# A change to a kernel

A Trainium2 kernel in raw Bass. Each change is traced through the code before it is run; then its result is given, and at the end why.

## The inputs

From the reference program:

~~~python
kernel_name = 'mk_xattn_ffn_d2_seqx_r4_0da4d4'
~~~

The reference program's inputs, by name, type and shape:

~~~text
x: float32 [16, 112, 256]
ctx_1024: float32 [16, 375, 256]
L0_xattn_Wqkv: float32 [256, 768]
L0_xattn_bqkv: float32 [768]
L0_xattn_Wqkv_aux: float32 [256, 768]
L0_xattn_bqkv_aux: float32 [768]
L0_xattn_Wo: float32 [256, 256]
L0_xattn_bo: float32 [256]
L0_xattn_g: float32 [16]
L0_ffn_W1: float32 [8, 256, 512]
L0_ffn_b1: float32 [8, 512]
L0_ffn_W2: float32 [8, 512, 256]
L0_ffn_b2: float32 [8, 256]
L0_ffn_Wr: float32 [256, 8]
L0_ffn_br: float32 [8]
L1_xattn_Wk: float32 [256, 256]
L1_xattn_Wv: float32 [256, 256]
L1_xattn_bv: float32 [256]
L1_xattn_Wq: float32 [256, 256]
L1_xattn_bq: float32 [256]
L1_xattn_Wo: float32 [256, 256]
L1_xattn_bo: float32 [256]
L1_ffn_Wg: float32 [256, 16]
L1_ffn_w1: float32 [16, 256, 1024]
L1_ffn_w2: float32 [16, 1024, 256]
~~~

## The kernel

This version passes the check below. Parts that the changes do not touch are left out, as marked.

~~~python
import math
from contextlib import ExitStack
import concourse.bass as bass
from concourse import mybir
F32 = mybir.dt.float32
BF16 = mybir.dt.bfloat16
I32 = mybir.dt.int32
ALU = mybir.AluOpType
ACT = mybir.ActivationFunctionType
AX = mybir.AxisListType.X
B, T, D = 16, 112, 256
S = 375
H, DH = 16, 16
KC, NC = 125, 3
CHUNKS = ((0, 128), (128, 128), (256, S - 256))
KV = S + T
# ... lines 17 to 20 left out
QK = NT * DH
ROWS = QK + 6
HG = 4
P = 128
E0, F0 = 8, 512
ROW_TILES = B * T // P
TILES = ROW_TILES + E0 - 1
E1, F1 = 16, 1024
C1 = (B * T) // E1
N = B * T
REGION = N + P
ROW0 = D + 1
# ... lines 33 to 44 left out
        self.parity = c % 2
# ... lines 46 to 53 left out
    def count(self, per=1, plus=0):
        const = per * self.c + plus
        assert const > (0 if self.looped() else -1)
        return const if isinstance(self.i, int) else self.i * (self.unroll * per) + const
# ... lines 58 to 69 left out
def steps(engine, step, n, first, last, end, unroll=2):
# ... lines 71 to 85 left out
def program(nc, a, out):
    with ExitStack() as ctx:
        g = Shared()
        g.nc = nc
        def sb(name, shape, dt=F32, where=ctx):
            return where.enter_context(nc.sbuf_tensor(name, shape, dt))
        def sem(name):
            handle = nc.alloc_semaphore(name=name)
            if g.phase_sems is not None:
                g.phase_sems.append(handle)
            return handle
# ... lines 97 to 104 left out
        def dram(name, shape, dt=F32):
            return nc.dram_tensor(name, shape, dt, kind="Internal").ap()
        def keep_busy(to, times):
            for _ in range(times):
                nc.tensor.matmul(to[:, 0:P], g.ident[:, :], g.ident[:, :], start=True, stop=True)
        g.sb, g.sem, g.dram, g.keep_busy = sb, sem, dram, keep_busy
        g.psum = ctx.enter_context(nc.psum_tensor("psum", [P, 8, 512], F32))
        g.bank = [g.psum[:, k, :] for k in range(8)]
        g.xs = sb("xs", [T, B, D])
        g.ident = sb("ident", [P, P])
# ... lines 115 to 118 left out
        g.sorted0 = dram("sorted0", (E0 * REGION + P, ROW0))
        g.made0 = dram("made0", (N, D))
        g.sorted1 = dram("sorted1", (E1 * C1, ROW1))
        g.w_qk = sb("a1_w_qk", [P, 2, D])
        g.w_vo = sb("a1_w_vo", [P, 2, D])
        g.u = sb("a1_u", [P, 2])
        g.row = sb("a1_row", [T, D])
        g.wg = sb("a1_wg", [P, 2, E1])
        g.s_w0 = sem("experts0_loaded")
        g.s_w2 = sem("experts0_down_loaded")
        g.s_qk = sem("qk_loaded")
        g.s_vo = sem("vo_loaded")
        g.s_biases = sem("biases_loaded")
        g.s_b1 = sem("b1_loaded")
        g.s_b2 = sem("b2_loaded")
        g.s_zero = sem("sorted_cleared")
        g.acc = [sb(f"counts{p}", [T, E0], BF16) for p in range(2)]
        g.empty = sb("empty", [P, ROW0])
        g.made_first = g.empty[0:T, 0:D]
        g.s_made = [sem(f"made_loaded{p}") for p in range(2)]
        g.s_rows = [sem(f"rows_loaded{p}") for p in range(2)]
# ... lines 140 to 142 left out
        g.s_ring1 = [sem(f"w1_loaded{k}") for k in range(4)]
        g.s_ring2 = [sem(f"w2_loaded{k}") for k in range(4)]
# ... lines 145 to 150 stand in the diff
        g.x_first = [sb(f"e1_x_in{k}", [C1, ROW1]) for k in range(2)]
        phase(attention1, nc, a, out, g)
        phase(ffn1, nc, a, out, g)
def ffn0_views(g):
    k2 = F0 // P
    late = g.stacks[:, 1:3, :].rearrange("p s n -> p (s n)")
    g.w2 = late[:, 0:E0 * k2 * D].rearrange("p (e k d) -> p e k d", e=E0, k=k2)
    last = g.stacks[:, 0, :]
    at = 0
    def part(words, pattern=None, **sizes):
# ... lines 161 to 165 left out
    g.weights = {n: part(2 * D, "p (k d) -> p k d", k=2) for n in ("Wk", "Wv", "Wq", "Wo")}
    g.b2 = part(E0 * D, "p (e d) -> p e d", e=E0)
    g.b1_rows = part(P)[0:E0 * k2, :]
    g.bq, g.bv = part(2), part(2)
def attention0(nc, a, g_):
    sem, dram, psum, bank, xs, ident, ident16 = g_.sem, g_.dram, g_.psum, g_.bank, g_.xs, g_.ident, g_.ident16
    neg_half, eps = g_.neg_half, g_.eps
    with ExitStack() as phase:
        def sb(name, shape, dt=F32):
            return g_.sb(name, shape, dt, phase)
        taken = 0
        def early(shape, dt=F32):
# ... lines 178 to 186 left out
        w_x = early([P, 2, 3 * D])
        w_aux = early([P, 2, 2 * D])
        wo = sb("wo", [P, 2, D])
        w_p = early([P, 2, 3, 2, P])
# ... lines 191 to 206 left out
        k_rest = early([P, 2, KV])
# ... lines 208 to 222 left out
        mixed = sb("mixed", [P, 2, T])
        sides = normed[0:ROWS, :, :, :].rearrange("t g s d -> t (g s d)").bitcast(BF16)[:, 0:KV]
# ... lines 225 to 237 stand in the diff
        s_mr = [sem(f"max_ready{p}") for p in range(2)]
        block = phase.enter_context(nc.Block())
        @block.sync
        def _(sp):
            def load_context(n):
                rows = a["ctx_1024"][n.at()]
# ... lines 244 to 268 left out
                        sp.sem_inc(s["sp_turns"], 1)
# ... lines 270 to 283 left out
                    sp.sem_inc(s["sp_turns"], 1)
# ... lines 285 to 295 left out
            def load_later(b):
# ... lines 297 to 304 left out
                if b.c == B + 3:
                    sp.wait_ge(s["logits_mm"], 16 * B)
                    for n in ("Wq", "Wk", "Wo", "Wv"):
                        loaded = g_.s_qk if n in ("Wq", "Wk") else g_.s_vo
                        sp.dma_start(g_.weights[n], a["L1_xattn_" + n].rearrange("(k p) d -> p k d", p=P)).then_inc(loaded, 16)
                    for b_, n in ((g_.bq, "L1_xattn_bq"), (g_.bv, "L1_xattn_bv")):
                        for k in range(2):
# ... lines 312 to 317 stand in the diff
                step(b)
                load_later(b)
            unrolled_steps(sp, whole_step)
            for p in range(2):
                sp.wait_ge(s_spill[p], 16 * B // 2)
            sp.wait_ge(g_.s_w0, 16 * E0)
            sp.wait_ge(g_.s_zero, 16)
        @block.gpsimd
        def _(pool):
# ... lines 327 to 351 left out
            def add_c(b):
                pool.wait_ge(s["xn_ready"], b.count(1, 1))
                row = xs[:, b.at(), :].rearrange("t o d -> t (o d)")
                nc.gpsimd.tensor_tensor(row, row, c_wide[:, :], ALU.add).then_inc(s["xc_ready"], 1)
            def step(b):
# ... lines 357 to 364 left out
                if b.real():
                    for k, (rest, parts, need) in enumerate(((q_rest, q_parts, 5), (k_rest, k_parts, 6))):
                        pool.wait_ge(s["rest_done"], b.count(6, need))
                        pool.sem_inc(s["pool_turns"], 1)
                        nc.gpsimd.tensor_copy(parts[b.parity][:, 1, :, :], rest[:, :, :]).then_inc(s["mid_done"], 1)
# ... lines 370 to 375 stand in the diff
            r.scattered_all(pool)
        @block.scalar
        def _(act):
            act.dma_start(w_x[:, :, :], a["L0_xattn_Wqkv"].rearrange("(a p) n -> p a n", p=P)).then_inc(s["w_loaded"], 16)
            act.dma_start(w_aux[:, :, :], a["L0_xattn_Wqkv_aux"][:, D:3 * D].rearrange("(a p) n -> p a n", p=P)).then_inc(s["w_loaded"], 16)
            g_row = a["L0_xattn_g"].rearrange("(o h) -> o h", o=1)
            act.dma_start(g_wide[:, :], g_row.broadcast_to((P, H))).then_inc(s["out_loaded"], 16)
            for o, name in enumerate(("L0_xattn_bqkv", "L0_xattn_bqkv_aux")):
                row = a[name][2 * D:3 * D].rearrange("(o n) -> o n", o=1)
# ... lines 385 to 388 left out
            def load_rest():
# ... lines 390 to 392 left out
                for p in range(3):
                    wide = sides[QK:ROWS, :].rearrange("k (o n) -> k o n", o=1).broadcast_to((ROWS - QK, H, KV))
                    act.dma_start(k_stack[p][QK:ROWS, :, :], wide).then_inc(s["sides_ready"], 16)
            def mixed_out(n, u):
                act.wait_ge(s["mixed_mm"], n.count(2, u + 1))
# ... lines 398 to 403 stand in the diff
            def step(b):
                if (b - 3).real():
# ... lines 406 to 417 left out
                if b.real():
# ... lines 419 to 421 left out
                    nc.scalar.copy(xt[b.parity][:, :, :], bank[0][:, 0:2 * T].rearrange("p (a t) -> p a t", a=2)).then_inc(s["xt_ready"], 1)
                    act.wait_ge(s["ct_mm"], b.count(1, 1))
                    if (b - 2).real():
                        act.wait_ge(s_spill[b.parity], (b - 2).turn(16, 16))
                    for h in range(2):
# ... lines 427 to 432 stand in the diff
                    if (b - 3).real():
                        act.wait_ge(s_mr[(b - 3).parity], (b - 3).turn(16, 16))
                    nc.scalar.copy(mt[:, :], bank[3][0:QK, 256:256 + T // 2].bitcast(BF16)).then_inc(s["mt_ready"], 1)
                    act.wait_ge(s["mt_ready"], n.count(1, 1))
                    act.dma_start(q_stack[n.third][QK:ROWS, :, :], mt[:, :]).then_inc(s_mr[n.parity], 16)
                if (b - 1).real():
# ... lines 439 to 444 left out
                    nc.scalar.copy(v[n.parity][0:last_rows, 2, :, 0:DH],
                                   bank[1][0:last_rows, 0:D].rearrange("p (h d) -> p h d", h=H)).then_inc(s["v_ready"], 1)
                    nc.scalar.copy(v[n.parity][0:T, 3, :, 0:DH],
                                   bank[1][0:T, D:2 * D].rearrange("p (h d) -> p h d", h=H)).then_inc(s["v_ready"], 1)
# ... lines 449 to 454 stand in the diff
                    if not b.looped() and b.c == 0:
# ... lines 456 to 474 left out
        def _(dve):
# ... lines 476 to 481 left out
                dve.sem_inc(s["dve_turns"], 1)
# ... lines 483 to 501 left out
            def gates():
# ... lines 503 to 509 left out
                for o in range(2):
                    row = bv[o].rearrange("t (h d) -> t h d", h=H)
                    wide = gate[0:T, o, :].rearrange("t (h o) -> t h o", o=1).broadcast_to((T, H, DH))
# ... lines 513 to 519 left out
            def normalise(n, u):
# ... lines 521 to 523 left out
                dve.sem_inc(s["dve_turns"], 1)
# ... lines 525 to 527 left out
                nc.vector.tensor_tensor(normed[:, :, :, :].rearrange("t g s (j d) -> t (g s j) d", d=DH), turned[:, :, 0:DH],
                                        inv_sum[u][:, :].rearrange("t (k o) -> t k o", o=1).broadcast_to((T, H, DH)), ALU.mult).then_inc(s["scaled"], 1)
# ... lines 530 to 535 stand in the diff
            def rest_qk(b):
                for h in range(2):
                    for o, (rest, high) in enumerate(((k_rest[:, h, S:KV], k_parts[b.parity][:, 0, h, S:KV]), (q_rest[:, h, :], q_parts[b.parity][:, 0, h, :]))):
                        nc.vector.scalar_tensor_tensor(out=rest, in0=bank[2][:, (2 * h + o) * T:(2 * h + o + 1) * T],
                                                       scalar=bias_t[:, h, 1 - o:2 - o], in1=high,
                                                       op0=ALU.add, op1=ALU.subtract).then_inc(s["rest_done"], 1)
            def step(b):
# ... lines 543 to 588 left out
                if (b - 3).real():
                    n = b - 3
                    dve.wait_ge(s["wo_mm"], n.count(1, 1))
# ... lines 592 to 597 stand in the diff
                    dve.wait_ge(s["c_mm"], 1)
                    nc.vector.tensor_tensor(c_wide[:, :], bank[5][0:T, 0:D], c_wide[:, :], ALU.add).then_inc(s["c_ready"], 1)
            unrolled_steps(dve, step)
        @block.tensor
        def _(pe):
# ... lines 603 to 645 left out
            def logits(n, k):
# ... lines 647 to 652 left out
                for j in range(4):
                    h = 4 * g + j
                    first = h * KV + lo
                    wide = min(P, H * KV - first)
# ... lines 657 to 659 left out
            def values(n, k):
# ... lines 661 to 665 left out
                for j in range(4):
                    h = 4 * g + j
                    col = (2 * (g % 2) + o) * T
# ... lines 669 to 674 stand in the diff
                                               ident[0:keys, 0:keys])
# ... lines 676 to 681 left out
            def step(b):
# ... lines 683 to 786 left out
                if (b - 3).real():
# ... lines 788 to 792 left out
                        last = nc.tensor.matmul(bank[1][0:T, 0:D], mixed[:, h, :], wo[:, h, :], start=(h == 0), stop=(h == 1))
# ... lines 794 to 802 stand in the diff
        return g.sb(f"{tag}_{name}", shape, dt, phase)
    r = Shared()
    r.number = sb("number", [T, B])
    r.down = sb("down", [T, experts])
    r.before = sb("before", [T, T], BF16)
    r.ones = sb("ones", [T, T], BF16)
# ... lines 809 to 814 left out
    r.over = sb("over", [T, 1])
# ... lines 816 to 864 left out
    def count(pe, n):
        pe.wait_ge(s["chosen"], n.count(1, 1))
        if (n - 1).real():
            pe.wait_ge(s["placing"], (n - 1).count(PLACING, 2))
        nc.tensor.matmul(counts, r.before[:, :], r.onehot[:, :], start=True, stop=False)
        nc.tensor.matmul(counts, r.ones[:, :], acc[n.parity][:, :], start=False, stop=True).then_inc(s["counted"], 1)
    def place_rows(dve, n, limit=None):
        dve.wait_ge(s["counted"], n.count(1, 1))
        nc.vector.tensor_tensor(acc[1 - n.parity][:, :], acc[n.parity][:, :], r.onehot[:, :], ALU.add).then_inc(s["placing"], 1)
        nc.vector.tensor_tensor(r.mine[:, :], counts, r.onehot[:, :], ALU.mult).then_inc(s["placing"], 1)
        dve.wait_ge(s["placing"], n.count(PLACING, 2))
        nc.vector.tensor_reduce(r.place[:, :], r.mine[:, :], AX, ALU.add).then_inc(s["placing"], 1)
# ... lines 877 to 879 left out
            nc.vector.tensor_scalar(r.over[:, :], r.place[:, :], float(limit), float(experts * region), ALU.is_ge, ALU.mult).then_inc(s["over"], 1)
# ... lines 881 to 888 left out
        pool.sem_inc(s["pool_turns"], 1)
# ... lines 890 to 895 left out
    r.constants, r.choose, r.count, r.place_rows, r.place_done = constants, choose, count, place_rows, place_done
# ... lines 897 to 902 left out
    def sb(name, shape, dt=F32):
        return g.sb(f"r0_{name}", shape, dt, phase)
# ... lines 905 to 912 left out
    r.rows = [sb(f"rows{p}", [T, ROW0]) for p in range(2)]
    r.xt = sb("xt", [P, 2, T])
    r.own = s
    acc, width = g.acc, ROW0
# ... lines 917 to 922 left out
        dve.sem_inc(s["dve_turns"], 1)
        nc.vector.bn_stats(r.stat[:, :], xs[:, n.at(), :].rearrange("t o d -> t (o d)")).then_inc(s["stats"], 1)
        dve.wait_ge(s["stats"], n.count(1, 1))
        dve.sem_inc(s["dve_turns"], 1)
# ... lines 927 to 959 left out
def ffn0(nc, a, g):
# ... lines 961 to 1108 stand in the diff
            x_in = [tb(f"t0_in{k}", [P, ROW0]) for k in range(4)]
            index = [tb(f"t0_index{k}", [P, 1], I32) for k in range(4)]
            xt2 = [tb(f"t0_xt{p}", [P, 2, P]) for p in range(2)]
            w1_now = [tb(f"t0_w1_{p}", [P, 2, F0]) for p in range(2)]
            hid = [tb(f"t0_hid{p}", [P, K2, P]) for p in range(2)]
# ... lines 1114 to 1120 left out
            with block:
                @block.sync
                def _(sp):
                    def load(j):
                        at = sp.value_load(offset_i[0:1, j.at()], min_val=0, max_val=E0 * REGION)
                        if (j - 4).real():
                            sp.wait_ge(s["x_mm"], (j - 4).count(1, 1))
# ... lines 1128 to 1134 stand in the diff
                        places = g.sorted1[part * P:(part + 1) * P, :].rearrange("p (h n) -> p h n", h=2)
                        empty = g.empty[:, :].rearrange("p (o n) -> p o n", o=1).broadcast_to((P, 2, ROW0))
                        sp.dma_start(places, empty).then_inc(g.s_zero, 16)
# ... lines 1138 to 1151 left out
                def _(pool):
                    def step(j):
                        if j.real():
                            pool.wait_ge(s_in[j.quarter], j.turn(16, 16, 4))
                            pool.sem_inc(s["pool_turns"], 1)
                            if (j - 4).real():
                                pool.wait_ge(s_out[j.parity], (j - 4).turn(16, 16))
                                pool.sem_inc(s["pool_turns"], 1)
                            nc.gpsimd.tensor_copy(index[j.quarter][:, :], x_in[j.quarter][:, D:D + 1]).then_inc(s["index_ready"], 1)
                        if (j - 1).real():
                            n = j - 1
                            pool.wait_ge(s["index_ready"], n.count(1, 1))
                            pool.wait_ge(s["down_copy"], n.count(1, 1))
                            pool.sem_inc(s["pool_turns"], 1)
# ... lines 1166 to 1172 stand in the diff
                @block.scalar
                def _(act):
                    def copy_in(j):
                        act.wait_ge(s["x_mm"], j.count(1, 1))
# ... lines 1177 to 1183 stand in the diff
                            e = act.value_load(owner_i[0:1, j.at()], min_val=0, max_val=E0 - 1)
                            if (j - 2).real():
                                act.wait_ge(s["down"], (j - 2).count(1, 1))
                            for f in range(K2):
# ... lines 1188 to 1196 left out
                def _(dve):
                    def take_weights(j):
                        e = dve.value_load(owner_i[0:1, j.at()], min_val=0, max_val=E0 - 1)
# ... lines 1200 to 1206 stand in the diff
                            take_weights(j + 1)
                        if not j.looped() and j.c == 1:
# ... lines 1209 to 1219 left out
                def _(pe):
                    def transpose_in(j):
                        pe.wait_ge(s_in[j.quarter], j.turn(16, 16, 4))
                        if (j - 2).real():
                            pe.wait_ge(s["x_copy"], (j - 2).count(1, 1))
# ... lines 1225 to 1232 stand in the diff
                            pe.wait_ge(s["w1_taken"], j.count(1, 1))
                            if (j - 2).real():
                                pe.wait_ge(s["hid"], (j - 2).count(K2, K2))
                            for f in range(K2):
# ... lines 1237 to 1243 left out
                        if (j - 1).real():
                            n = j - 1
                            e = pe.value_load(owner_i[0:1, n.at()], min_val=0, max_val=E0 - 1)
                            pe.wait_ge(s["hid"], n.count(K2, K2))
                            if (n - 2).real():
                                pe.wait_ge(s["down_copy"], (n - 2).count(1, 1))
                            for f in range(K2):
                                last = nc.tensor.matmul(bank[6 + n.parity][:, 0:D], hid[n.parity][:, f, :],
# ... lines 1252 to 1258 stand in the diff
        def sb(name, shape, dt=F32):
            return g.sb("a1_" + name, shape, dt, phase)
        def pair(name, shape, dt=F32):
            return [sb(f"{name}{p}", shape, dt) for p in range(2)]
        def psem(name):
            return [g.sem(f"a1_{name}{p}") for p in range(2)]
        made = [g.made_first, sb("made1", [T, D])]
# ... lines 1266 to 1273 left out
        w_qk, w_vo, u, row, wg = g.w_qk, g.w_vo, g.u, g.row, g.wg
        neg_max, total, inverse = pair("neg_max", [T, 1]), pair("total", [T, 1]), pair("inverse", [T, 1])
# ... lines 1276 to 1281 left out
        acc = pair("acc", [T, E1], BF16)
        rows = pair("rows", [T, ROW1])
# ... lines 1284 to 1287 left out
        with block:
# ... lines 1289 to 1296 left out
                        sp.sem_inc(s["sp_turns"], 1)
# ... lines 1298 to 1306 left out
                            sp.sem_inc(s["sp_turns"], 1)
# ... lines 1308 to 1312 left out
                            sp.sem_inc(s["sp_turns"], 1)
# ... lines 1314 to 1316 left out
                        sp.sem_inc(s["sp_turns"], 1)
# ... lines 1318 to 1408 left out
                    dve.sem_inc(s["dve_turns"], 1)
# ... lines 1410 to 1423 left out
                    dve.sem_inc(s["dve_turns"], 1)
# ... lines 1425 to 1450 left out
                        dve.sem_inc(s["dve_turns"], 1)
# ... lines 1452 to 1468 left out
            def _(pe):
                def step(b):
# ... lines 1471 to 1538 left out
                    if (b - 3).real():
# ... lines 1540 to 1545 left out
                        for h in range(2):
                            last = nc.tensor.matmul(bank[7][0:T, n.rows(E1)], xt3[n.parity][:, h, :], minus_wg[:, h, :], start=(h == 0), stop=(h == 1))
# ... lines 1548 to 1554 stand in the diff
        src = a["L1_ffn_w1"][e.at()].rearrange("o (k p) f -> p (o k) f", p=P)
# ... lines 1556 to 1559 left out
def ffn1(nc, a, out, g):
    bank = g.bank
    KF = F1 // P
# ... lines 1563 to 1566 left out
    with ExitStack() as experts:
        def tb(name, shape, dt=F32):
# ... lines 1569 to 1571 left out
        xt, hid, y = tb("xt", [P, 2, C1]), tb("hid", [P, KF, C1]), tb("y", [C1, D])
        block = nc.Block()
        with block:
# ... lines 1575 to 1579 left out
                        sp.sem_inc(s["sp_turns"], 1)
                        sp.wait_ge(s["down_copy"], (e - 4).count(1, 1))
                        sp.sem_inc(s["sp_turns"], 1)
# ... lines 1583 to 1586 left out
                        sp.sem_inc(s["sp_turns"], 1)
# ... lines 1588 to 1590 left out
                        sp.sem_inc(s["sp_turns"], 1)
# ... lines 1592 to 1594 left out
                        sp.sem_inc(s["sp_turns"], 1)
# ... lines 1596 to 1602 left out
                        pool.sem_inc(s["pool_turns"], 1)
                        if (e - 4).real():
                            pool.wait_ge(s_out[e.parity], (e - 4).turn(16, 16))
                            pool.sem_inc(s["pool_turns"], 1)
                        nc.gpsimd.tensor_copy(index[e.quarter][:, :], x_in[e.quarter][:, ROW1 - 1:ROW1]).then_inc(s["index_ready"], 1)
# ... lines 1608 to 1611 left out
                        pool.sem_inc(s["pool_turns"], 1)
# ... lines 1613 to 1635 left out
            def _(dve):
                def step(e):
                    if (e - 2).real():
# ... lines 1639 to 1642 left out
                        rows = x_in[n.quarter]
# ... lines 1644 to 1654 left out
            def _(pe):
                def transpose_in(e):
                    pe.wait_ge(s_in[e.parity], e.turn(16, 16))
                    if (e - 2).real():
                        pe.wait_ge(s["x_copy"], (e - 2).count(1, 1))
# ... lines 1660 to 1666 stand in the diff
                        pe.wait_ge(s["x_copy"], e.count(1, 1))
# ... lines 1668 to 1691 left out
def kernel(**inputs):
# ... lines 1693 to 1697 left out
    for name, value in inputs.items():
        array = np.ascontiguousarray(value)
        arrays[f"in_{name}"] = array
        args[name] = nc.dram_tensor(f"in_{name}", array.shape, mybir.dt.from_np(array.dtype), kind="ExternalInput").ap()
# ... lines 1702 to 1704 left out
~~~

## The check

Each version is built for the chip and then run in the instruction-level simulator with its race detector on. The run must end, and the outputs must be finite and agree with the reference within bounds. A version can fail by a data race, a semaphore race, a deadlock, NaN or inf, wrong values, a read of memory that it has not written, or a refusal by the build. The simulator fills memory that was never written with NaN and refuses most reads of bytes that still belong to an earlier tile.

## Change 1, to the kernel above

~~~diff
--- before.py
+++ after.py
@@ -145,6 +145,9 @@
         with ExitStack() as layer0:
             g.w1 = sb("w1", [P, E0, 2, F0], F32, layer0)
             g.stacks = sb("stacks", [P, 3, STACK], F32, layer0)
+            g.b1 = sb("b1", [P, E0, F0 // P], F32, layer0)
+            g.owner_i = sb("owner_i", [1, TILES], I32, layer0)
+            g.offset_i = sb("offset_i", [1, TILES], I32, layer0)
             ffn0_views(g)
             phase(attention0, nc, a, g)
             phase(ffn0, nc, a, g)
@@ -225,13 +228,32 @@
         bv = [probs[o][0:T, :, :].rearrange("t j q -> t (j q)")[:, 0:D] for o in range(2)]
         bv_mix, bv_t = mixed_rows[:, :, :].rearrange("t u d -> t (u d)"), mixed
         r = router0(nc, g_, phase, bank[4], bank[5])
+        nexts_i = sb("nexts_i", [1, E0], I32)
+        wo_t, bv_wide = w_x[:, :, 0:D], w_aux[:, :, 0:T]
+        def slot(k, n):
+            return w_p[0:1, k // 6, k // 2 % 3, k % 2, 0:n]
+        sizes = dict(tile_no=TILES, edges=ROW_TILES, regions=E0, one_row=E0, taken=E0, tiles_of=E0, tiles_to=E0,
+                     owner=TILES, start=TILES, local=TILES, inside=TILES, offset=TILES)
+        table = {name: slot(k, n) for k, (name, n) in enumerate(sizes.items())}
+        passed = k_rest[0:1, 0, 0:TILES * E0].rearrange("t (j e) -> t j e", e=E0)
+        ends = k_rest[0:1, 1, 0:TILES * E0].rearrange("t (j e) -> t j e", e=E0)
+        over = k_rest[0:1, 0, 2 * P:2 * P + E0 * ROW_TILES].rearrange("t (e r) -> t e r", e=E0)
+        PAD = P + T
+        def pad(engine, experts):
+            engine.wait_ge(s["nexts_ready"], 1)
+            empty = g_.empty[0:PAD // 2, :].rearrange("p (o n) -> p o n", o=1).broadcast_to((PAD // 2, 2, ROW0))
+            for e in experts:
+                at = engine.value_load(nexts_i[0:1, e:e + 1], min_val=0, max_val=E0 * REGION - PAD)
+                places = g_.sorted0[bass.ds(at, PAD), :].rearrange("(o p) n -> p o n", o=2)
+                engine.dma_start(places, empty).then_inc(s["padded"], 16)
         s = {n: sem(n) for n in """consts w_loaded w_made bias_made bias_mm bias_ready x0_loaded x1_loaded x2_loaded x3_loaded x5_loaded bias_loaded out_loaded sides_made sides_ready
             g_limit g_exp gate_step inv_gate_ready bv_mix bv_mm bv_t c_mm c_ready
             ln_stats_ready ln_mv_ready ln_eps_ready ln_rstd_ready xn_ready xc_ready
             xt_mm ct_mm xt_ready ct_ready v01_mm v23_mm v_ready qk_mm ka0_mm ka1_mm
             high_done rest_done mid_done low_done scored max_done msplit mt_mm mt_ready
             logits_mm exp_done pv_done pv_out turned_mm inverted scaled mixed_made mixed_mm mixed_ready wo_mm x1_ready
-            dve_turns pool_turns sp_turns""".split()}
+            dve_turns pool_turns sp_turns
+            table_made totals nexts_ready padded table_step setup_mm setup_copy b1_mm b1_made row_made""".split()}
         s_spill = [sem(f"ct_spilled{p}") for p in range(2)]
         s_ctx = [sem(f"ctx_loaded{p}") for p in range(2)]
         s_stack = [sem(f"stack_ready{p}") for p in range(3)]
@@ -312,6 +334,7 @@
                             sp.dma_start(b_[:, k:k + 1], a[n][k * P:(k + 1) * P].rearrange("(p o) -> p o", o=1)).then_inc(g_.s_biases, 16)
                     sp.dma_start(g_.row[:, :], a["L1_xattn_bo"].rearrange("(o n) -> o n", o=1).broadcast_to((T, D))).then_inc(g_.s_biases, 16)
                     sp.dma_start(g_.wg[:, :, :], a["L1_ffn_Wg"].rearrange("(k p) e -> p k e", p=P)).then_inc(g_.s_biases, 16)
+                    pad(sp, range(3, E0))
                     sp.dma_start(g_.b1_rows, a["L0_ffn_b1"].rearrange("e (f p) -> (e f) p", p=P)).then_inc(g_.s_b1, 16)
                     sp.dma_start(g_.b2, a["L0_ffn_b2"].rearrange("(o e) d -> o e d", o=1).broadcast_to((P, E0, D))).then_inc(g_.s_b2, 16)
             def whole_step(b):
@@ -370,6 +393,13 @@
                         pool.wait_ge(s["mid_done"], b.count(2, k + 1))
                         nc.gpsimd.tensor_tensor(parts[b.parity][:, 2, :, :], rest[:, :, :],
                                                 parts[b.parity][:, 1, :, :], ALU.subtract).then_inc(s["low_done"], 1)
+                if b.c == B + 2:
+                    for name, step_, count in (("tile_no", 1, TILES), ("edges", P, ROW_TILES), ("regions", REGION, E0)):
+                        nc.gpsimd.iota(table[name], [[step_, count]], base=0, channel_multiplier=0,
+                                       allow_small_or_imprecise_dtypes=True).then_inc(s["table_made"], 1)
+                    nc.gpsimd.memset(table["one_row"], 1.0).then_inc(s["table_made"], 1)
+                if b.c == B + 3:
+                    pool.wait_ge(s["padded"], 16 * E0)
                 if (b - 4).real():
                     r.scatter(pool, b - 4, r.rows, g_.sorted0, E0 * REGION)
             unrolled_steps(pool, step)
@@ -398,6 +428,16 @@
                 if (n - 1).real():
                     act.wait_ge(s["wo_mm"], (n - 1).count(1, 1))
                 nc.scalar.copy(mixed[:, u, :], bank[6 + u][:, 0:T]).then_inc(s["mixed_ready"], 1)
+            def setup_copies():
+                act.wait_ge(s["setup_mm"], 2)
+                nc.scalar.copy(wo_t, bank[0][:, :].rearrange("p (k d) -> p k d", k=2)).then_inc(s["setup_copy"], 1)
+                nc.scalar.copy(g_.w_qk[:, :, :], bank[2][:, :].rearrange("p (k d) -> p k d", k=2)).then_inc(s["setup_copy"], 1)
+                act.wait_ge(g_.s_biases, 16 * 6)
+                nc.scalar.copy(bv_wide, g_.bv[:, :].rearrange("p (k o) -> p k o", o=1).broadcast_to((P, 2, T))).then_inc(s["setup_copy"], 1)
+                act.wait_ge(s["setup_mm"], 3)
+                nc.scalar.mul(g_.u[:, :], bank[3][:, 0:2], D ** -0.5).then_inc(s["setup_copy"], 1)
+                act.wait_ge(s["setup_mm"], 4)
+                nc.scalar.copy(g_.w_vo[:, :, :], bank[1][:, :].rearrange("p (k d) -> p k d", k=2)).then_inc(s["setup_copy"], 1)
             def high_k(b, h):
                 nc.scalar.activation(k_parts[b.parity][:, 0, h, 0:S], bank[(0, 3)[h]][:, 0:S], ACT.Identity,
                                      bias=bias_t[:, h, 2:3]).then_inc(s["high_done"], 1)
@@ -427,6 +467,8 @@
                         nc.scalar.copy(ct[b.parity][:, h, :], bank[1 + h][:, 0:S]).then_inc(s["ct_ready"], 1)
                 if (b - 4).real():
                     r.copy_in(act, b - 4)
+                if b.c == B + 3:
+                    setup_copies()
                 if (b - 2).real():
                     n = b - 2
                     act.wait_ge(s["mt_mm"], n.count(1, 1))
@@ -449,6 +491,8 @@
                 if (b - 3).real():
                     mixed_out(b - 3, 0)
                     mixed_out(b - 3, 1)
+                if b.c == B + 2:
+                    pad(act, range(3))
                 if b.real():
                     if (b - 2).real():
                         act.wait_ge(s_stack[(b - 2).third], (b - 2).turn(192, 192, 3))
@@ -530,6 +574,46 @@
                 dve.wait_ge(s["scaled"], n.count(2, u + 1))
                 nc.vector.tensor_tensor(mixed_rows[:, u, :].rearrange("t (g d) -> t g d", g=2), normed[:, :, 0, :], normed[:, :, 1, :],
                                         ALU.add).then_inc(s["mixed_made"], 1)
+            def lay_out():
+                step, vec = s["table_step"], nc.vector
+                def wide(name, rows, to):
+                    pattern = "t (o e) -> t o e" if rows else "t (j o) -> t j o"
+                    return table[name].rearrange(pattern, o=1).broadcast_to(to)
+                dve.wait_ge(s["totals"], 2)
+                vec.tensor_copy(table["taken"], bank[7][0:1, E0:2 * E0]).then_inc(step, 1)
+                dve.wait_ge(step, 1)
+                vec.tensor_tensor(over, wide("taken", False, (1, E0, ROW_TILES)), wide("edges", True, (1, E0, ROW_TILES)),
+                                  ALU.is_gt).then_inc(step, 1)
+                dve.wait_ge(step, 2)
+                vec.tensor_reduce(table["tiles_of"], over, AX, ALU.add).then_inc(step, 1)
+                dve.wait_ge(step, 3)
+                vec.tensor_tensor_scan(table["tiles_to"], table["one_row"], table["tiles_of"], 0.0, ALU.mult, ALU.add).then_inc(step, 1)
+                dve.wait_ge(step, 4)
+                vec.tensor_tensor(passed, wide("tiles_to", True, (1, TILES, E0)), wide("tile_no", False, (1, TILES, E0)),
+                                  ALU.is_le).then_inc(step, 1)
+                dve.wait_ge(step, 5)
+                vec.tensor_reduce(table["owner"], passed, AX, ALU.add).then_inc(step, 1)
+                vec.tensor_tensor(ends, passed, wide("tiles_to", True, (1, TILES, E0)), ALU.mult).then_inc(step, 1)
+                dve.wait_ge(step, 7)
+                vec.tensor_reduce(table["start"], ends, AX, ALU.max).then_inc(step, 1)
+                vec.tensor_scalar(table["inside"], table["owner"], float(E0), float(P), ALU.is_lt, ALU.mult).then_inc(step, 1)
+                vec.tensor_scalar(g_.owner_i[:, :], table["owner"], float(E0 - 1), None, ALU.min).then_inc(step, 1)
+                dve.wait_ge(step, 8)
+                vec.tensor_tensor(table["local"], table["tile_no"], table["start"], ALU.subtract).then_inc(step, 1)
+                dve.wait_ge(step, 11)
+                vec.tensor_tensor(table["local"], table["local"], table["inside"], ALU.mult).then_inc(step, 1)
+                dve.wait_ge(step, 12)
+                vec.scalar_tensor_tensor(out=table["offset"], in0=table["owner"], scalar=float(REGION), in1=table["local"],
+                                         op0=ALU.mult, op1=ALU.add).then_inc(step, 1)
+                dve.wait_ge(step, 13)
+                vec.tensor_copy(g_.offset_i[:, :], table["offset"]).then_inc(step, 1)
+                dve.wait_ge(s["b1_mm"], 1)
+                vec.tensor_copy(g_.b1[:, :, :], bank[0][:, 0:E0 * (F0 // P)].rearrange("p (e f) -> p e f", e=E0)).then_inc(s["b1_made"], 1)
+                dve.wait_ge(s["setup_mm"], 5)
+                vec.tensor_tensor(g_.row[:, :], bank[6][0:T, 0:D], g_.row[:, :], ALU.add).then_inc(s["row_made"], 1)
+                dve.wait_ge(step, 14)
+                dve.wait_ge(s["b1_made"], 1)
+                dve.wait_ge(s["row_made"], 1)
             def rest_k(b, h):
                 nc.vector.scalar_tensor_tensor(out=k_rest[:, h, 0:S], in0=bank[(0, 3)[h]][:, 0:S], scalar=bias_t[:, h, 2:3],
                                                in1=k_parts[b.parity][:, 0, h, 0:S], op0=ALU.add, op1=ALU.subtract).then_inc(s["rest_done"], 1)
@@ -592,6 +676,12 @@
                     dve.wait_ge(s["xc_ready"], n.count(1, 1))
                     row = xs[:, n.at(), :].rearrange("t o d -> t (o d)")
                     nc.vector.tensor_tensor(row, bank[1][0:T, 0:D], row, ALU.add).then_inc(s["x1_ready"], 1)
+                if b.c == B + 2:
+                    dve.wait_ge(s["table_made"], 4)
+                    dve.wait_ge(s["totals"], 1)
+                    nc.vector.tensor_tensor(nexts_i[:, :], bank[7][0:1, 0:E0], table["regions"], ALU.add).then_inc(s["nexts_ready"], 1)
+                if b.c == B + 3:
+                    lay_out()
                 if b.c == 1:
                     gates()
                 if b.c == 2:
@@ -669,6 +759,43 @@
                     last = nc.tensor.matmul(bank[6 + g // 2][32 * j:32 * j + 32, col:col + T], v[n.parity][0:keys, chunk, h, :],
                                             probs[k % 4][0:keys, j, :], start=(c <= 1), stop=(c == 0 or c == 3))
                 last.then_inc(s["pv_done"], 1)
+            def total(n):
+                pe.wait_ge(r.s["placing"], n.count(3, 1))
+                if n.c == B - 1:
+                    pe.wait_ge(s["nexts_ready"], 1)
+                at = (n.c - (B - 2)) * E0
+                nc.tensor.matmul(bank[7][0:1, at:at + E0], r.ones[:, 0:1], g_.acc[1 - n.parity][:, :], start=True, stop=True).then_inc(s["totals"], 1)
+            def product(to, left, right):
+                for m in range(2):
+                    for k in range(2):
+                        last = nc.tensor.matmul(to[:, m * D:(m + 1) * D], left[:, k, m * P:(m + 1) * P], right[:, k, :],
+                                                start=(k == 0), stop=(k == 1))
+                return last
+            def setup_first():
+                weights = g_.weights
+                pe.wait_ge(g_.s_qk, 32)
+                product(bank[2], weights["Wq"], weights["Wk"]).then_inc(s["setup_mm"], 1)
+                pe.wait_ge(g_.s_vo, 32)
+                for k in range(2):
+                    for m in range(2):
+                        last = nc.tensor.transpose(bank[0][:, k * D + m * P:k * D + (m + 1) * P], weights["Wo"][:, m, k * P:(k + 1) * P], ident[:, :])
+                last.then_inc(s["setup_mm"], 1)
+            def setup_rest():
+                weights = g_.weights
+                pe.wait_ge(g_.s_biases, 16 * 6)
+                for m in range(2):
+                    for k in range(2):
+                        last = nc.tensor.matmul(bank[3][:, m:m + 1], weights["Wk"][:, k, m * P:(m + 1) * P], g_.bq[:, k:k + 1],
+                                                start=(k == 0), stop=(k == 1))
+                last.then_inc(s["setup_mm"], 1)
+                pe.wait_ge(s["setup_copy"], 1)
+                product(bank[1], weights["Wv"], wo_t).then_inc(s["setup_mm"], 1)
+                pe.wait_ge(g_.s_b1, 16)
+                nc.tensor.transpose(bank[0][:, 0:E0 * (F0 // P)], g_.b1_rows[:, :], ident[0:E0 * (F0 // P), 0:E0 * (F0 // P)]).then_inc(s["b1_mm"], 1)
+                pe.wait_ge(s["setup_copy"], 3)
+                for k in range(2):
+                    last = nc.tensor.matmul(bank[6][0:T, 0:D], bv_wide[:, k, :], wo_t[:, k, :], start=(k == 0), stop=(k == 1))
+                last.then_inc(s["setup_mm"], 1)
             def turn_context(b, h):
                 for c, (lo, keys) in enumerate(CHUNKS):
                     last = nc.tensor.transpose(bank[1 + h][:, lo:lo + keys], ctx_in[b.parity][0:keys, c, h * P:(h + 1) * P],
@@ -794,9 +921,17 @@
                     last.then_inc(s["wo_mm"], 1)
                 if (b - 4).real() and not b.real():
                     if b.c > B + 2:
-                        g_.keep_busy(bank[2], 2)
+                        g_.keep_busy(bank[6], 4)
                     r.count(pe, b - 4)
-                    g_.keep_busy(bank[2], {B: 4, B + 1: 3, B + 2: 6, B + 3: 6, B + 4: 12}[b.c])
+                    if b.c < B + 2:
+                        g_.keep_busy(bank[2], {B: 4, B + 1: 3}[b.c])
+                    else:
+                        total(b - 4)
+                        if b.c == B + 2:
+                            setup_first()
+                        else:
+                            setup_rest()
+                            g_.keep_busy(bank[4], 4)
             unrolled_steps(pe, step)
 def batch_routing(nc, g, phase, experts, region, tag, scores, scored, counts, acc, expd=None):
     def sb(name, shape, dt=F32):
@@ -961,148 +1096,10 @@
     bank = g.bank
     K2 = F0 // P
     with ExitStack() as phase:
-        def sb(name, shape, dt=F32):
-            return g.sb("f0_" + name, shape, dt, phase)
-        weights, bq, bv, b2, w2, b1_rows = g.weights, g.bq, g.bv, g.b2, g.w2, g.b1_rows
-        wo_t = sb("wo_t", [P, 2, D])
-        bv_wide = sb("bv_wide", [P, 2, T])
-        TABLE = 15
-        SETUP = 5
-        b1 = sb("b1", [P, E0, K2])
-        ones = sb("ones", [T, 1], BF16)
-        tile_no = sb("tile_no", [1, TILES])
-        edges = sb("edges", [1, ROW_TILES])
-        regions = sb("regions", [1, E0])
-        nexts = sb("nexts", [1, E0])
-        nexts_i = sb("nexts_i", [1, E0], I32)
-        taken = sb("taken", [1, E0])
-        over = sb("over", [1, E0, ROW_TILES])
-        one_row = sb("one_row", [1, E0])
-        tiles_of = sb("tiles_of", [1, E0])
-        tiles_to = sb("tiles_to", [1, E0])
-        passed = sb("passed", [1, TILES, E0])
-        ends = sb("ends", [1, TILES, E0])
-        owner = sb("owner", [1, TILES])
-        start = sb("start", [1, TILES])
-        local = sb("local", [1, TILES])
-        inside = sb("inside", [1, TILES])
-        offset = sb("offset", [1, TILES])
-        owner_i = sb("owner_i", [1, TILES], I32)
-        offset_i = sb("offset_i", [1, TILES], I32)
-        s = {n: g.sem("f0_" + n) for n in """b1_mm b1_made setup_mm setup_copy row_made made summed step nexts_ready padded x_mm x_copy w1_taken up hid down down_copy
-            index_ready sp_turns pool_turns""".split()}
+        b1, b2, w2, owner_i, offset_i = g.b1, g.b2, g.w2, g.owner_i, g.offset_i
+        s = {n: g.sem("f0_" + n) for n in "x_mm x_copy w1_taken up hid down down_copy index_ready sp_turns pool_turns".split()}
         s_in = [g.sem(f"f0_tile_loaded{k}") for k in range(4)]
         s_out = [g.sem(f"f0_tile_stored{p}") for p in range(2)]
-        def lay_out_pool(pool):
-            for t, step, n in ((tile_no, 1, TILES), (edges, P, ROW_TILES), (regions, REGION, E0)):
-                nc.gpsimd.iota(t[:, :], [[step, n]], base=0, channel_multiplier=0,
-                               allow_small_or_imprecise_dtypes=True).then_inc(s["made"], 1)
-            nc.gpsimd.memset(one_row[:, :], 1.0).then_inc(s["made"], 1)
-            nc.gpsimd.memset(ones[:, :], 1.0).then_inc(s["made"], 1)
-        def lay_out_pe(pe):
-            g.keep_busy(bank[7], 4)
-            pe.wait_ge(s["made"], 5)
-            nc.tensor.matmul(bank[5][0:1, 0:E0], ones[:, :], g.acc[B % 2][:, :], start=True, stop=True).then_inc(s["summed"], 1)
-            def product(to, left, right):
-                for m in range(2):
-                    for k in range(2):
-                        last = nc.tensor.matmul(to[:, m * D:(m + 1) * D], left[:, k, m * P:(m + 1) * P], right[:, k, :],
-                                                start=(k == 0), stop=(k == 1))
-                return last
-            pe.wait_ge(g.s_qk, 32)
-            product(bank[1], weights["Wq"], weights["Wk"]).then_inc(s["setup_mm"], 1)
-            pe.wait_ge(g.s_vo, 32)
-            for k in range(2):
-                for m in range(2):
-                    last = nc.tensor.transpose(bank[0][:, k * D + m * P:k * D + (m + 1) * P], weights["Wo"][:, m, k * P:(k + 1) * P], g.ident[:, :])
-            last.then_inc(s["setup_mm"], 1)
-            pe.wait_ge(g.s_biases, 16 * 6)
-            for m in range(2):
-                for k in range(2):
-                    last = nc.tensor.matmul(bank[3][:, m:m + 1], weights["Wk"][:, k, m * P:(m + 1) * P], bq[:, k:k + 1],
-                                            start=(k == 0), stop=(k == 1))
-            last.then_inc(s["setup_mm"], 1)
-            pe.wait_ge(s["setup_copy"], 1)
-            product(bank[2], weights["Wv"], wo_t).then_inc(s["setup_mm"], 1)
-            pe.wait_ge(s["setup_copy"], 3)
-            for k in range(2):
-                last = nc.tensor.matmul(bank[4][0:T, 0:D], bv_wide[:, k, :], wo_t[:, k, :], start=(k == 0), stop=(k == 1))
-            last.then_inc(s["setup_mm"], 1)
-            pe.wait_ge(g.s_b1, 16)
-            nc.tensor.transpose(bank[6][:, 0:E0 * K2], b1_rows[:, :], g.ident[0:E0 * K2, 0:E0 * K2]).then_inc(s["b1_mm"], 1)
-            g.keep_busy(bank[7], 8)
-            pe.wait_ge(s["step"], TABLE)
-            pe.wait_ge(s["b1_made"], 1)
-            pe.wait_ge(s["setup_copy"], SETUP)
-            pe.wait_ge(s["row_made"], 1)
-            pe.wait_ge(g.s_w2, 16 * E0)
-        def pad(engine, experts):
-            engine.wait_ge(s["nexts_ready"], 1)
-            for e in experts:
-                at = engine.value_load(nexts_i[0:1, e:e + 1], min_val=0, max_val=E0 * REGION - P)
-                engine.dma_start(g.sorted0[bass.ds(at, P), :], g.empty[:, :]).then_inc(s["padded"], 16)
-        def lay_out_sp(sp):
-            pad(sp, range(0, E0 // 2))
-            sp.wait_ge(s["padded"], 16 * E0)
-            sp.wait_ge(s["step"], TABLE)
-        def lay_out_act(act):
-            pad(act, range(E0 // 2, E0))
-            act.wait_ge(s["setup_mm"], 2)
-            nc.scalar.copy(wo_t[:, :, :], bank[0][:, :].rearrange("p (k d) -> p k d", k=2)).then_inc(s["setup_copy"], 1)
-            nc.scalar.copy(g.w_qk[:, :, :], bank[1][:, :].rearrange("p (k d) -> p k d", k=2)).then_inc(s["setup_copy"], 1)
-            act.wait_ge(g.s_biases, 16 * 6)
-            nc.scalar.copy(bv_wide[:, :, :], bv[:, :].rearrange("p (k o) -> p k o", o=1).broadcast_to((P, 2, T))).then_inc(s["setup_copy"], 1)
-            act.wait_ge(s["setup_mm"], 4)
-            nc.scalar.mul(g.u[:, :], bank[3][:, 0:2], D ** -0.5).then_inc(s["setup_copy"], 1)
-            nc.scalar.copy(g.w_vo[:, :, :], bank[2][:, :].rearrange("p (k d) -> p k d", k=2)).then_inc(s["setup_copy"], 1)
-            act.wait_ge(s["setup_copy"], SETUP)
-            act.wait_ge(s["step"], TABLE)
-            act.wait_ge(s["b1_made"], 1)
-        def lay_out_dve(dve):
-            step = s["step"]
-            vec = nc.vector
-            def wide(t, rows, to):
-                pattern = "t (o e) -> t o e" if rows else "t (j o) -> t j o"
-                return t[:, :].rearrange(pattern, o=1).broadcast_to(to)
-            dve.wait_ge(s["made"], 5)
-            dve.wait_ge(s["summed"], 1)
-            vec.tensor_tensor(nexts[:, :], bank[5][0:1, 0:E0], regions[:, :], ALU.add).then_inc(step, 1)
-            dve.wait_ge(step, 1)
-            vec.tensor_copy(nexts_i[:, :], nexts[:, :]).then_inc(s["nexts_ready"], 1)
-            vec.tensor_copy(taken[:, :], bank[5][0:1, 0:E0]).then_inc(step, 1)
-            dve.wait_ge(step, 2)
-            vec.tensor_tensor(over[:, :, :], wide(taken, False, (1, E0, ROW_TILES)), wide(edges, True, (1, E0, ROW_TILES)),
-                              ALU.is_gt).then_inc(step, 1)
-            dve.wait_ge(step, 3)
-            vec.tensor_reduce(tiles_of[:, :], over[:, :, :], AX, ALU.add).then_inc(step, 1)
-            dve.wait_ge(step, 4)
-            vec.tensor_tensor_scan(tiles_to[:, :], one_row[:, :], tiles_of[:, :], 0.0, ALU.mult, ALU.add).then_inc(step, 1)
-            dve.wait_ge(step, 5)
-            vec.tensor_tensor(passed[:, :, :], wide(tiles_to, True, (1, TILES, E0)), wide(tile_no, False, (1, TILES, E0)),
-                              ALU.is_le).then_inc(step, 1)
-            dve.wait_ge(step, 6)
-            vec.tensor_reduce(owner[:, :], passed[:, :, :], AX, ALU.add).then_inc(step, 1)
-            vec.tensor_tensor(ends[:, :, :], passed[:, :, :], wide(tiles_to, True, (1, TILES, E0)), ALU.mult).then_inc(step, 1)
-            dve.wait_ge(step, 8)
-            vec.tensor_reduce(start[:, :], ends[:, :, :], AX, ALU.max).then_inc(step, 1)
-            vec.tensor_scalar(inside[:, :], owner[:, :], float(E0), float(P), ALU.is_lt, ALU.mult).then_inc(step, 1)
-            vec.tensor_scalar(owner_i[:, :], owner[:, :], float(E0 - 1), None, ALU.min).then_inc(step, 1)
-            dve.wait_ge(step, 9)
-            vec.tensor_tensor(local[:, :], tile_no[:, :], start[:, :], ALU.subtract).then_inc(step, 1)
-            dve.wait_ge(step, 12)
-            vec.tensor_tensor(local[:, :], local[:, :], inside[:, :], ALU.mult).then_inc(step, 1)
-            dve.wait_ge(step, 13)
-            vec.scalar_tensor_tensor(out=offset[:, :], in0=owner[:, :], scalar=float(REGION), in1=local[:, :],
-                                     op0=ALU.mult, op1=ALU.add).then_inc(step, 1)
-            dve.wait_ge(step, 14)
-            vec.tensor_copy(offset_i[:, :], offset[:, :]).then_inc(step, 1)
-            dve.wait_ge(step, 15)
-            dve.wait_ge(s["b1_mm"], 1)
-            vec.tensor_copy(b1[:, :, :], bank[6][:, 0:E0 * K2].rearrange("p (e f) -> p e f", e=E0)).then_inc(s["b1_made"], 1)
-            dve.wait_ge(s["b1_made"], 1)
-            dve.wait_ge(s["setup_mm"], 5)
-            vec.tensor_tensor(g.row[:, :], bank[4][0:T, 0:D], g.row[:, :], ALU.add).then_inc(s["row_made"], 1)
-            dve.wait_ge(s["row_made"], 1)
         with ExitStack() as tiles:
             def tb(name, shape, dt=F32):
                 return g.sb(name, shape, dt, tiles)
@@ -1128,7 +1125,6 @@
                             sp.wait_ge(s["index_ready"], (j - 4).count(1, 1))
                             sp.sem_inc(s["sp_turns"], 1)
                         sp.dma_start(x_in[j.quarter][:, :], g.sorted0[bass.ds(at, P), :]).then_inc(s_in[j.quarter], 16)
-                    lay_out_sp(sp)
                     for c in range(4):
                         load(Item(0, c, TILES))
                     def clear_places(part):
@@ -1166,7 +1162,6 @@
                             pool.indirect_dma_start(out=g.made0, out_offset=bass.IndirectOffsetOnAxis(index[n.quarter][:, 0:1], 0),
                                                     in_=y[n.parity][:, :], in_offset=None, bounds_check=N - 1,
                                                     oob_is_err=False).then_inc(s_out[n.parity], 16)
-                    lay_out_pool(pool)
                     tile_steps(pool, step)
                     pool.wait_ge(s_out[0], 16 * ((TILES + 1) // 2))
                     pool.wait_ge(s_out[1], 16 * (TILES // 2))
@@ -1177,7 +1172,6 @@
                         if (j - 2).real():
                             act.wait_ge(s["up"], (j - 2).count(2, 2))
                         nc.scalar.copy(xt2[j.parity][:, :, :], bank[2 + j.parity][:, 0:2 * P].rearrange("p (k t) -> p k t", k=2)).then_inc(s["x_copy"], 1)
-                    lay_out_act(act)
                     copy_in(Item(0, 0, TILES))
                     def step(j):
                         if j.real():
@@ -1200,7 +1194,6 @@
                         if (j - 2).real():
                             dve.wait_ge(s["up"], (j - 2).count(2, 2))
                         nc.vector.tensor_copy(w1_now[j.parity][:, :, :], g.w1[:, bass.ds(e, 1), :, :].rearrange("p o k f -> p (o k) f")).then_inc(s["w1_taken"], 1)
-                    lay_out_dve(dve)
                     take_weights(Item(0, 0, TILES))
                     def step(j):
                         if (j + 1).real():
@@ -1225,8 +1218,9 @@
                         for h in range(2):
                             last = nc.tensor.transpose(bank[2 + j.parity][:, h * P:(h + 1) * P], x_in[j.quarter][:, h * P:(h + 1) * P], g.ident[:, :])
                         last.then_inc(s["x_mm"], 1)
-                    lay_out_pe(pe)
+                    g.keep_busy(bank[7], 6)
                     transpose_in(Item(0, 0, TILES))
+                    pe.wait_ge(g.s_w2, 16 * E0)
                     def step(j):
                         if j.real():
                             pe.wait_ge(s["x_copy"], j.count(1, 1))
@@ -1252,7 +1246,7 @@
                                                         w2[:, bass.ds(e, 1), f, :].rearrange("p o d -> p (o d)"), start=(f == 0), stop=(f == K2 - 1))
                             last.then_inc(s["down"], 1)
                     tile_steps(pe, step)
-                    g.keep_busy(bank[0], 14)
+                    g.keep_busy(bank[0], 24)
 def attention1(nc, a, out, g):
     bank, xs, ident = g.bank, g.xs, g.ident
     with ExitStack() as phase:
@@ -1548,7 +1542,7 @@
                         last.then_inc(s["logits_mm"], 1)
                 g.keep_busy(bank[0], 10)
                 attention_steps(pe, step)
-                g.keep_busy(bank[0], 14)
+                g.keep_busy(bank[0], 22)
 def load_w(nc, sp, a, g, e, which):
     k = e.quarter
     if which == 1:
@@ -1660,7 +1654,7 @@
                     for h in range(2):
                         last = nc.tensor.transpose(bank[4 + e.parity][:, h * C1:(h + 1) * C1], x_in[e.quarter][:, h * P:(h + 1) * P], g.ident[0:C1, 0:C1])
                     last.then_inc(s["x_mm"], 1)
-                g.keep_busy(bank[0], 8)
+                g.keep_busy(bank[0], 2)
                 transpose_in(Item(0, 0, E1, 4))
                 def step(e):
                     if e.real():
~~~

### Trace

1. Hunks in order.
 - `layer0`: `b1`, `owner_i`, `offset_i` become allocations that outlive attention0.
 - attention0 setup: `nexts_i`, views `wo_t` (in `w_x`), `bv_wide` (in `w_aux`), `table` (in `w_p`), `passed`/`ends`/`over` (in `k_rest`), `pad` with `PAD = 240`, nine semaphores.
 - sync: `pad(sp, range(3, E0))` at B+3.
 - gpsimd: iotas and memset at B+2; a wait on `padded` before scatter 15.
 - scalar: `setup_copies` at B+3, `pad(act, range(3))` at B+2.
 - vector: `nexts_i` at B+2, `lay_out` at B+3.
 - tensor: `total` (bank 7), `setup_first` (banks 2, 0), `setup_rest` (banks 3, 1, 0, 6), other warming matmuls.
 - ffn0: the same setup removed; PE waits for `s_w2` after the first transpose. Later hunks alter only warming counts.

2. Padding range. `total(14)` at B+2 multiplies `r.ones[:, 0:1]` by `acc[1 - 0]`. `place_rows(14)` wrote `acc[1]` as `acc[0] + onehot`, so it counts batches 0..14, at most 15*112 = 1680 rows. REGION = 1792+128 = 1920, and 1680+240 = 1920, so a pad ends inside its own region. `max_val=E0 * REGION - PAD` equals 7*1920+1680, the largest possible start. Batch 15 adds at most 112 rows, leaving 128 pad rows behind them, which one 128-row tile needs.

3. Can a pad erase batch 15, or batch 14 still in flight? Scatter 15 follows `pool.wait_ge(s["padded"], 16 * E0)` = 128, and three pads from ACT plus five from SP give exactly 8*16. Only the full total is waited for. Batch 14 rows lie below the pad start, so the bytes are disjoint. Closed by the wait and the arithmetic.

4. Pad shapes. `sorted0[ds(at, 240)]` as `(o p) n -> p o n` with o=2 is (120, 2, 257); the source is `empty[0:120]` broadcast to (120, 2, 257). A repeated source is allowed in a DMA; the destination names each row once. The memset of `g.empty` is in lines left out; the earlier kernel read the same buffer.

5. Circular waits at B+2? ACT stands in `pad` until `nexts_ready`. DVE needs `totals` 1 and `table_made` 4. PE issues `total(14)` after `count(pe, 14)` and before `setup_first`, so its wait for `s_qk` 32 does not hold back the total. The printed `copy_in(act, b-4)` and both `mixed_out` calls precede ACT's pad. SP loads the weights at B+3 after `logits_mm` 16*B, all issued before `wo` of batch 15. `placing` waits for `n.count(3, 1)` = 43, then 46; with three printed increments per batch, this is the addition that writes `acc`. The definition of PLACING is not printed.

6. Circular waits at B+3? SP's pad needs only the earlier `nexts_ready`. ACT's `setup_copies` waits for `setup_mm` 2 from PE's B+2. PE waits `setup_copy` 1 before product 4, ACT waits 4 only for its fifth copy, and PE's wait for 3 is met by `wo_t`, `w_qk`, `bv_wide`. DVE waits `totals` 2, `b1_mm` 1, `setup_mm` 5, all from PE instructions that do not need DVE's `lay_out`. No cycle.

7. PSUM, bank 7. Its previous content is the mixed transpose of batch 15, copied by ACT; PE's `wo` needs both `mixed` halves. The second total writes columns 8..15 with `start=True` while DVE might read 0..7; `if n.c == B - 1: pe.wait_ge(s["nexts_ready"], 1)` closes that. The Trainium skill's PSUM page says `first_mm` clears bits over the bank and not data, so stored counts survive.

8. Banks 0, 1, 2, 3, 6. Bank 0 holds the Wo transpose until ACT's first copy; the b1 transpose follows `setup_copy` 1. Bank 1 was read by DVE for `x1_ready` of batch 15; PE passed `chosen` 16 in `count(15)`, which comes from DVE after that read. Bank 2 is written once and the later warming no longer touches it. Bank 3 receives `u` after `mt` was copied. Bank 6 gets warming and then the `row` product on the same engine; DVE reads after `setup_mm` 5. Warming of bank 4 follows `chosen` 16; whether any engine reads that bank after `chosen` is in lines left out.

9. Table slots. Twelve names: k//6 in 0..1, k//2%3 in 0..2, k%2, so all distinct; each holds at most 21 of 128 words. `passed` uses 0..167, `over` 256..367, `ends` row 1 0..167, all under 487. The default type is F32, so REGION multiples are exact.

10. DVE chain count: taken 1, over 2, tiles_of 3, tiles_to 4, passed 5, owner 6, ends 7, start 8, inside 9, owner_i 10, local 11 then 12, offset 13, offset_i 14. `local` waits 8, covering `start`; the product waits 11, covering `inside`; the final wait is 14. The vector page names a semaphore as one cure for a same-engine read after write, and each read here has one.

11. Are the reused operands dead? `w_x` and `w_aux` are written at B+3, after PE's `setup_mm` 2. Pool writes `w_p` at B+2 after handling scatter 13, which depends on PE's `wo` of batch 13 in step B, later than all work of step B-1. `k_rest` was read by pool in step B-1 and DVE writes it after `table_made`.

12. Do these `early` buffers share bytes with something loaded late? `wo` and `mixed`, used through B+2, are plain `sb`, whereas `w_x`, `w_aux`, `w_p`, `k_rest` come from `early`. If `early` carves from `g.w1`, the tables would share bytes with the expert loads. The body of `early` and the w1 loads are left out, so this stays open and cannot be followed to a failure.

13. Removed waits in ffn0. `b1`, `row` and the offsets are awaited by DVE at the end of `lay_out`; `padded` by pool; `scattered_all` still ends pool's stream. `s_w0` is awaited by SP, and `s_w2` by PE before the first down product. `w_qk`, `w_vo`, `u` are ACT writes inside the finished block. `PAD` transfers finish before the phase ends.

14. Weighing: counts, addresses, banks and waits agree on the printed lines. The riskiest new access is the pad of `sorted0` during scattering, closed by the wait for `padded` 128 and the 1680+240 = 1920 bound. The open aliasing of step 12 is the main doubt; it would show as a data race. The forecast is a pass.

Verdict before the run: it passes the check (chance of passing: 66 in 100).

### Result

The version passed the check. It also gave the right result on a Trainium2 chip.

## Why change 1 passed

A near version failed with a data race:

~~~text
PsumBankConflict: PSUM bank conflict (core 0): PE WRITE(psum) and the earlier DVE READ(psum) both use PSUM bank 5, partitions 0-31, and nothing orders them: the earlier instruction is DVE instruction #822 and engine PE is only synchronized with DVE instructions through #821.
Prior Instruction I-4099 : DVE TensorTensor out=[dt.float32@r0_mine_set:[[8, 112], [1, 8]]] in=[dt.float32@psum_set+2560:[[4096, 112], [1, 8]], dt.bfloat16@r0_onehot_set:[[8, 112], [1, 8]]] op=AluOpType.mult  update:S[r0_placing]++1
[cut]
~~~

From that version to this one:

~~~diff
--- before.py
+++ after.py
@@ -932,5 +932,5 @@
                         else:
                             setup_rest()
-                            g_.keep_busy(bank[5], 4)
+                            g_.keep_busy(bank[4], 4)
             unrolled_steps(pe, step)
 def batch_routing(nc, g, phase, experts, region, tag, scores, scored, counts, acc, expd=None):
~~~

The easiest place to break is the warming at the end of the B+3 step: `g_.keep_busy(bank[4], 4)`. `router0(nc, g_, phase, bank[4], bank[5])` and the message's `psum_set+2560` (5*512 fp32 elements) place the routing counts in bank 5. `place_rows` first adds into `acc` and then reads `counts` into `r.mine`, each with its own `placing` increment.

On `placing`, `total(15)` waits only for `n.count(3, 1)` = 46, the `acc` addition. That matches the message: PE is synchronized through #821, and #822 is the unordered read of bank 5. Warming in bank 5 would therefore write while DVE may read. The waits in `setup_rest` concern SP loads and ACT copies and bring PE no later DVE progress.

Bank 4 holds the scores. `r.count` has already made PE wait for `chosen` 16, likely incremented after DVE's last read of the scores; the body of `choose` is left out. The rule, that a PE write and a DVE read of one bank and quadrant need ordering, comes from the message and from the Trainium skill's PSUM page. That page reports real collisions on trn2. The near version's run on a chip: not run.

The trace in hindsight. Step 1 miscounts: the diff adds ten semaphore names, not nine (`table_made` through `row_made`); nothing in the verdict depends on it. The pass rests most on step 8, which recorded that bank 4's warming follows `chosen` 16 but left its later readers open. The trace ranked the `sorted0` pad as riskiest and never weighed that `total` waits for 46, one increment short of the `mine` read; that is the edge the near version broke. Its pad arithmetic holds: 1680+240 = 1920, and 8 pads give 128. Steps 8 and 12 rested on left-out lines; the simulator's pass settles for this run that bank 4 has no unordered reader and that the `early` views raise no race. Step 5 leaned on an unprinted PLACING, though the message's order of #821 and #822 fits its reading of 46.

To carry over. When warming matmuls or setup products move into a running loop, take for each target bank its last reader and check that the semaphore value PE has waited for covers that read, not merely the instruction just before it on the same engine.
